# A change to a kernel

A Trainium2 kernel in Tile for eight cores. Each change is traced through the code before it is run; then its result is given, and at the end why.

## The inputs

From the reference program:

~~~python
kernel_name = 'mk_adj_preln_d2_adj_r2_4a18cd'
_drawn_inputs = setup_float32
def setup_float32(seed: int=0):
    np.random.seed(seed)
    _w = jnp.asarray
    def _rec_inputs():
        import jax
        import jax.numpy as jnp
        _gk = jax.random.key(0)
        x = -0.0005207 + 1.001 * jax.random.normal(jax.random.fold_in(_gk, 1), (2048, 256), jnp.float32)
        _w = (1.0 + jnp.arange(2048, dtype=jnp.float32)) ** (-0.5)
        _w = _w / _w.mean()
        _pij = jnp.clip(0.0078125 * _w[:, None] * _w[None, :], 0.0, 1.0)
        _a = jax.random.uniform(jax.random.fold_in(_gk, 2), (2048, 2048)) < _pij
        _af = _a.astype(jnp.float32)
        adj = _af
        return (x, adj)
    x, adj = _rec_inputs()
    def _L0_gnn_setup():
        import jax, jax.numpy as jnp
        import numpy as np
        N = 2048
        INPUT_DIM = 256
        KEY_DIM = 64
        OUT_DIM = 256
        N_HEADS = 8
        IDENTITY_BIAS = 0.01
        MASK_VAL = 1e+16
        def _xavier(key, shape, gain=np.sqrt(2.0)):
            std = gain * np.sqrt(2.0 / (shape[-2] + shape[-1]))
            return jax.random.normal(key, shape, dtype=jnp.float32) * np.float32(std)
        key = jax.random.key(0)
        kx, ka, kk, kq, kv, ko = jax.random.split(key, 6)
        node_matrix = jax.random.normal(kx, (N, INPUT_DIM), dtype=jnp.float32)
        adjacency_matrix = jax.random.bernoulli(ka, 0.01, (N, N)).astype(jnp.float32)
        Wks = _xavier(kk, (N_HEADS, INPUT_DIM, KEY_DIM))
        Wqs = _xavier(kq, (N_HEADS, INPUT_DIM, KEY_DIM))
        Wvs = _xavier(kv, (N_HEADS, INPUT_DIM, KEY_DIM))
        Wo = _xavier(ko, (N_HEADS, KEY_DIM, OUT_DIM))
        return {'node_matrix': node_matrix, 'adjacency_matrix': adjacency_matrix, 'Wks': Wks, 'Wqs': Wqs, 'Wvs': Wvs, 'Wo': Wo}
    _L0_gnn_all = _L0_gnn_setup()
    _L0_gnn_in = {k: v for k, v in _L0_gnn_all.items() if k in ('Wks', 'Wqs', 'Wvs', 'Wo')}
    del _L0_gnn_all
    def _L1_gnn_setup():
        import jax, jax.numpy as jnp
        import numpy as np
        EPS = 1e-08
        key = jax.random.key(0)
        k1, k2, k3, k4 = jax.random.split(key, 4)
        N, IN, OUT = (4096, 256, 256)
        x = jax.random.normal(k1, (N, IN), dtype=jnp.float32)
        adj = jax.random.uniform(k2, (N, N), dtype=jnp.float32)
        W = jax.random.normal(k3, (OUT, IN), dtype=jnp.float32) * (1.0 / np.sqrt(IN))
        b = jax.random.normal(k4, (OUT,), dtype=jnp.float32) * 0.01
        return {'x': x, 'adj': adj, 'W': W, 'b': b}
    _L1_gnn_all = _L1_gnn_setup()
    _L1_gnn_in = {k: v for k, v in _L1_gnn_all.items() if k in ('W', 'b')}
    del _L1_gnn_all
    return {'x': x, 'adj': adj, 'L0_gnn_Wks': _L0_gnn_in['Wks'], 'L0_gnn_Wqs': _L0_gnn_in['Wqs'], 'L0_gnn_Wvs': _L0_gnn_in['Wvs'], 'L0_gnn_Wo': _L0_gnn_in['Wo'], 'L1_gnn_W': _L1_gnn_in['W'], 'L1_gnn_b': _L1_gnn_in['b']}
def setup_float32(seed=0):
    import zlib
    import numpy as np
    out = dict(_drawn_inputs(seed))
    spreads = {}
    factors = {'L1_gnn_b': 8.0}
    for name, (base, spread) in spreads.items():
        noise = np.random.default_rng([zlib.crc32(name.encode()), seed]).standard_normal(out[name].shape)
        drawn = base * np.exp(spread * noise) if base else spread * noise
        out[name] = jnp.asarray(drawn.astype(out[name].dtype))
    for name, factor in factors.items():
        out[name] = (out[name] * factor).astype(out[name].dtype)
    return out
def setup_inputs():
    return {k: jnp.asarray(v).astype(jnp.bfloat16) for k, v in setup_float32(0).items()}
~~~

## The kernel

This version passes the check below. Parts that the changes do not touch are left out, as marked.

~~~python
import math
import concourse.bass as bass
from concourse import mybir
BF = mybir.dt.bfloat16
F32 = mybir.dt.float32
ACT = mybir.ActivationFunctionType
ALU = mybir.AluOpType
GROUPS = [list(range(8))]
N, D, H, KD = 2048, 256, 8, 64
# ... lines 10 to 16 stand in the diff
    return {"x": (rows, None), "adj": (rows, None)}
def kernel(tc, ins, outs):
    nc = tc.nc
    out = outs[0]
    x_d, adj_d = ins["x"], ins["adj"]
    wk_d, wq_d, wv_d, wo_d = (ins["L0_gnn_" + k] for k in ("Wks", "Wqs", "Wvs", "Wo"))
    w_d, b_d = ins["L1_gnn_W"], ins["L1_gnn_b"]
    pid = nc.vector.partition_id()
    nc.scalar.preload_act_table_set("natural_log_exp_and_others")
    with (
        tc.sbuf_pool(name="const", bufs=1) as cp,
        tc.sbuf_pool(name="work", bufs=3) as wp,
        tc.psum_pool(name="psum", bufs=1) as pp,
    ):
        kr = [cp.tile([128, 8, ROWS], BF, name=f"kr{i}") for i in range(NP)]
        vr = [cp.tile([128, 8, VC], BF, name=f"vr{i}") for i in range(NP)]
        hr = [cp.tile([128, 8, D + 2], BF, name=f"hr{i}") for i in range(2)]
        recs = cp.tile([128, 2, NP, 2], F32, name="recs")
        ones = cp.tile([128, 1], BF, name="ones")
        half = cp.tile([128, 1], F32, name="half")
        orr = [cp.tile([128, 8, D], BF, name=f"orr{i}") for i in range(2)]
        shared = [*kr, *vr, *hr, *orr]
        x_sb = cp.tile([128, 2, 2, D], BF, name="x_sb")
        wl = {nm: cp.tile([128, H, 2 * KD], BF, name="w" + nm) for nm in "kqv"}
        lnd = cp.tile([128, 4], F32, name="lnd")
        wl2 = {nm: cp.tile([128, 2, 2 * KD], BF, name="w2" + nm) for nm in "kq"}
        wr = {nm: [cp.tile([128, 2, n], BF, name=f"r{nm}{n}") for n in (128, 384)] for nm in "kq"}
        adj_sb = [cp.tile([128, N], BF, name=f"adj{t}") for t in range(2)]
        wo_sb = cp.tile([128, NP, 2, D], BF, name="wo_sb")
        wo_mean = cp.tile([128, NP, 1], F32, name="wo_mean")
        ssq = cp.tile([128, 1], F32, name="ssq")
        w_sb = cp.tile([128, 2, D], BF, name="w_sb")
        b_sb = cp.tile([128, D], BF, name="b_sb")
        zeros = cp.tile([128, 128], BF, name="zeros")
# ... lines 51 to 53 left out
        ks = [cp.tile([128, ROWS], BF, name=f"ks{i}") for i in range(NP)]
        vs = cp.tile([128, NP, 2, 2, VW], BF, name="vs")
        qs = [cp.tile([128, 2, 128], BF, name=f"qs{c}") for c in range(NP)]
        hn = cp.tile([128, 2, D], BF, name="hn")
        hT = [cp.tile([128, 2, 128], BF, name=f"hT{t}") for t in range(2)]
        AT = [cp.tile([128, 16, 128], BF, name=f"AT{t}") for t in range(2)]
# ... lines 60 to 64 left out
        wT = cp.tile([128, 2, D], BF, name="wT")
        xb = cp.tile([128, 2, D], F32, name="xb")
        def load_w(nm, src, eng, h0, h1):
            dst = wl2[nm] if h1 == 2 else wl[nm]
            eng.dma_start(out=dst[:, 0:h1 - h0, :], in_=src[h0:h1, :, :].rearrange("h (p i) k -> p h (i k)", i=2))
        def reorder_w(nm, part, eng):
            src, n = ((wl2[nm], 2), (wl[nm], 6))[part]
            eng.tensor_copy(out=wr[nm][part][:].rearrange("p i (h k) -> p h i k", h=n),
                            in_=src[:, 0:n, :].rearrange("p h (i k) -> p h i k", i=2))
        def load_adj(t):
            nc.sync.dma_start(out=adj_sb[t][:], in_=adj_d[t * 128:(t + 1) * 128, :])
        def hold(t):
            nc.gpsimd.memset(t, 0.0)
        def layernorm_stats(src, name):
            st = wp.tile([128, 6], F32, name="st" + name)
            nc.vector.bn_stats(st[:], src)
            mv = wp.tile([128, 2], F32, name="mv" + name)
            nc.vector.bn_aggr(mv[:], st[:])
            return mv
        def rsqrt(dst, src, eps_ap):
# ... lines 85 to 91 stand in the diff
            own = bass.ds(pid * ROWS + t * 128, 128)
            nc.vector.tensor_tensor(out=adjm[:, own], in0=adjm[:, own], in1=ident[:], op=ALU.max)
            nc.vector.tensor_scalar(out=bias[:], in0=adjm[:], scalar1=-1.0, scalar2=1e16, op0=ALU.add, op1=ALU.mult)
            eye = wp.tile([128, 128], F32, name="slow_eye", bufs=1)
            nc.vector.tensor_scalar_mul(out=eye[:], in0=ident[:], scalar1=0.01)
            nc.vector.tensor_tensor(out=bias[:, own], in0=bias[:, own], in1=eye[:], op=ALU.add)
            x1 = pp.tile([128, D], F32, name="slow_x1", tag="tr")
            nc.tensor.matmul(x1[:], ident[:], x_sb[:, t, 0, :], start=True, stop=False)
            for c in range(NP):
                att = wp.tile([128, 2, KD], BF, name="slow_att")
# ... lines 102 to 108 stand in the diff
                        cols = slice(512 * j, 512 * j + 512)
                        nc.vector.scalar_tensor_tensor(out=S[:, cols], in0=ps[:], scalar=KD ** -0.5, in1=bias[:, cols],
                                                       op0=ALU.mult, op1=ALU.add)
                    top = wp.tile([128, 1], F32, name="slow_top")
                    nc.vector.tensor_reduce(out=top[:], in_=S[:], axis=mybir.AxisListType.X, op=ALU.max)
                    neg = wp.tile([128, 1], F32, name="slow_neg")
                    nc.vector.tensor_scalar_mul(out=neg[:], in0=top[:], scalar1=-1.0)
                    p = wp.tile([128, N], BF, name="slow_p", bufs=1)
# ... lines 117 to 123 stand in the diff
                    a = pp.tile([128, VW], F32, name="slow_av", tag="av")
                    for kt in range(16):
                        o = ((kt % 2) * 2 + hh) * VW
                        nc.tensor.matmul(a[:], pT[:, kt, :], vr[c][:, kt // 2, o:o + VW], start=kt == 0, stop=kt == 15)
# ... lines 128 to 134 stand in the diff
                nc.tensor.matmul(x1[:], attT[:], wo_sb[:, c, 0, :], start=False, stop=c == 3)
            mv = layernorm_stats(x1[:], "s")
            ln = wp.tile([128, 1], F32, name="slow_ln")
            nc.scalar.activation(ln[:], mv[:, 1:2], ACT.Ln, bias=eps[:, 0:1])
            sc = wp.tile([128, 1], F32, name="slow_rs")
            nc.scalar.activation(sc[:], ln[:], ACT.Exp, scale=-0.5, bias=lnd[:, 2 + t:3 + t])
            xm = wp.tile([128, D], F32, name="slow_xm")
            nc.vector.tensor_scalar(out=xm[:], in0=x1[:], scalar1=mv[:, 0:1], scalar2=0.0, op0=ALU.subtract, op1=ALU.max)
# ... lines 143 to 153 stand in the diff
            gather(hr[t], h1[:])
            nc.vector.tensor_tensor(out=xb[:, t, :], in0=x1[:], in1=b_sb[:], op=ALU.add)
        with (
            tc.collective(replica_groups=GROUPS, shared_outs=[t[:] for t in shared], sems=len(shared)) as cc,
            tc.manual_schedule(),
        ):
            sem = {id(t): s for t, s in zip(shared, cc.sems)}
# ... lines 161 to 168 stand in the diff
            load_w("k", wk_d, nc.scalar, 0, 2)
            load_w("q", wq_d, nc.scalar, 0, 2)
            load_adj(0)
            load_w("k", wk_d, nc.sync, 2, 8)
            load_w("v", wv_d, nc.scalar, 0, 8)
            nc.gpsimd.memset(ones[:], 1.0)
            nc.gpsimd.memset(half[:], -0.5)
            nc.gpsimd.memset(minus[:], -1.0)
            nc.vector.memset(eps[:, 0:1], 1e-5)
            nc.vector.memset(eps[:, 1:2], 1e-8)
            nc.gpsimd.memset(ident[:], 0.0)
            nc.gpsimd.affine_select(out=ident[:], in_=ident[:], compare_op=ALU.not_equal, fill=1.0, base=0,
                                    pattern=[[-1, 128]], channel_multiplier=1)
            nc.vector.memset(zeros[:], 0.0)
            nc.gpsimd.memset(vs[:], 1.0)
            nc.gpsimd.tensor_scalar(out=eyeb[:], in0=ident[:], scalar1=math.exp(0.01), scalar2=0.0, op0=ALU.mult, op1=ALU.add)
            mvs = [layernorm_stats(x_sb[:, t, 0, :], f"a{t}") for t in range(2)]
            rss = []
            for t in range(2):
                rs = wp.tile([128, 1], F32, name=f"rs{t}")
                rsqrt(rs[:], mvs[t][:, 1:2], eps[:, 0:1])
                rss.append(rs)
            for t in range(2):
# ... lines 192 to 205 stand in the diff
                                         hT[t][:, i, :], start=i == 0, stop=i == 1)
                return ps
            def project_k(c, eng):
                ps = project("k", c)
                if eng is nc.scalar:
                    eng.copy(ks[c][:], ps[:])
                else:
                    eng.tensor_copy(out=ks[c][:], in_=ps[:])
            def project_q(c):
# ... lines 215 to 221 stand in the diff
                for j in range(pieces):
                    dst, src = AT[t][:, k0 + j * m:k0 + (j + 1) * m, :], ps[:, j * m:(j + 1) * m, :]
                    if eng is nc.scalar:
                        eng.copy(dst, src)
                    else:
                        eng.tensor_copy(out=dst, in_=src)
            def diagonal(t):
                return AT[t][:, bass.ds(pid * 2 + t, 1), :]
            def patch_adj(t):
                nc.vector.tensor_copy(out=raw[:, t:t + 1, :], in_=diagonal(t))
                nc.vector.tensor_tensor(out=diagonal(t), in0=raw[:, t:t + 1, :], in1=eyeb[:].unsqueeze(1), op=ALU.max)
# ... lines 233 to 239 stand in the diff
                return ps
            def store_v(ps, t, eng):
                dst, src = vs[:, :, t, :, 0:KD], ps[:].rearrange("p (c h) k -> p c h k", c=NP)
                if eng is nc.scalar:
                    eng.copy(dst, src)
                else:
                    eng.tensor_copy(out=dst, in_=src)
            def send_v(c):
                gather(vr[c], vs[:, c, :, :, :].rearrange("p t h w -> p (t h w)"))
            def send_k(c):
                gather(kr[c], ks[c][:])
            def count_degrees(t):
                ps = pp.tile([128, 1], F32, name="dg", tag="tr")
                for kt in range(16):
                    nc.tensor.matmul(ps[:], AT[t][:, kt, :], ones[:], start=kt == 0, stop=False)
                nc.tensor.matmul(ps[:], delta[:, t, :], minus[:], start=False, stop=True)
                return ps
            def store_degrees(t, ps):
                nc.vector.tensor_copy(out=deg[:, t:t + 1], in_=ps[:])
            reorder_w("q", 0, nc.vector)
            project_k(0, nc.scalar)
            send_k(0)
            hold(wl["q"][0:1, 0, 0:1])
            load_w("q", wq_d, nc.sync, 2, 8)
            transpose_adj(0, 0, 8, nc.scalar)
            reorder_w("k", 1, nc.vector)
            project_q(0)
# ... lines 267 to 312 stand in the diff
                                         start=kt == 0 and hh == 0, stop=kt == 15, skip_group_check=True)
            def reciprocals(t, c):
                nc.vector.reciprocal(recs[:, t, c, :].unsqueeze(2), av[t, c][:, :, KD:VW])
            def scale_att(t, c, eng):
                a = av.pop((t, c))
                rec = recs[:, t, c, :]
                att = wp.tile([128, 2, KD], BF, name="att")
                if eng is nc.scalar:
                    for hh in range(2):
                        eng.activation(att[:, hh, :], a[:, hh, 0:KD], ACT.Copy, scale=rec[:, hh:hh + 1])
                else:
                    eng.tensor_tensor(out=att[:], in0=a[:, :, 0:KD], in1=rec.unsqueeze(2).broadcast_to([128, 2, KD]), op=ALU.mult)
                atT[t, c] = att
            def normalise(t, c):
                reciprocals(t, c)
# ... lines 328 to 334 stand in the diff
                    eng.copy(attT[:], tp[:])
                else:
                    eng.tensor_copy(out=attT[:], in_=tp[:])
                atT[t, c] = attT
            def project_out(t, cs, part=0):
                if t not in wo:
                    wo[t] = pp.tile([128, t + 1, D], F32, name="wo", tag="av" if t else "tr")
                if t == 1 and cs[0] == 0:
                    nc.tensor.matmul(wo[t][:, part, :], ident[:], x_sb[:, t, part, :], start=part == 1, stop=False, skip_group_check=True)
                for c in cs:
                    nc.tensor.matmul(wo[t][:, part, :], atT[t, c][:], wo_sb[:, c, part, :], start=t == 0 and c == 0, stop=c == 3,
                                     skip_group_check=True)
# ... lines 347 to 353 stand in the diff
                for c in cs:
                    for d in range(2):
                        nc.tensor.matmul(xT[t][:, d, :], wo_sb[:, c, 1, d * 128:(d + 1) * 128], atT[t, c][:], start=False, stop=c == 3,
                                         skip_group_check=True)
            def relu_first():
                xm = wp.tile([128, D], BF, name="xm0")
# ... lines 360 to 366 stand in the diff
                nc.scalar.copy(xm[:], ps[:])
                xT[0] = xm
            def relu_rows(t):
                xm = wp.tile([128, 2, 128], BF, name="xm")
# ... lines 371 to 377 stand in the diff
            def keep_rows():
                x1 = cp.tile([128, D], F32, name="x1")
                nc.vector.tensor_tensor(out=x1[:], in0=wo[0][:, 0, :], in1=x_sb[:, 0, 0, :], op=ALU.add)
                wo[0] = x1
            def row_stats(t):
                row[t] = layernorm_stats(wo[t][:], "b")
            def row_scale(t):
                sc = wp.tile([128, 1], F32, name="sc1")
                if t == 0:
                    mv = row[0]
                    ve = wp.tile([128, 1], F32, name="ve")
                    nc.gpsimd.tensor_tensor(out=ve[:], in0=mv[:, 1:2], in1=eps[:, 0:1], op=ALU.add)
                    nc.gpsimd.tensor_tensor(out=ve[:], in0=ve[:], in1=half[:], op=ALU.pow)
                    nc.gpsimd.tensor_tensor(out=sc[:], in0=ve[:], in1=dis[:, 0:1], op=ALU.mult)
                else:
                    sq = wp.tile([128, D], F32, name="sq")
                    nc.scalar.activation(sq[:], wo[1][:, 1, :], ACT.Square, accum_out=ssq[:])
                    ln = wp.tile([128, 1], F32, name="lnv")
                    nc.scalar.activation(ln[:], ssq[:], ACT.Ln, bias=eps[:, 0:1], scale=1.0 / D)
                    nc.scalar.activation(sc[:], ln[:], ACT.Exp, scale=-0.5, bias=lnd[:, 2 + t:3 + t])
                row[t] = sc
            cnts = {}
            def row_counts(t):
                h1 = wp.tile([128, D + 2], BF, name="h1")
                nc.vector.memset(h1[:, D + 1:D + 2], 0.0)
                low = wp.tile([128, 8], F32, name="low")
                rec = recs[:, t, :, :].rearrange("p c h -> p (c h)")
                nc.vector.tensor_scalar(out=low[:], in0=rec, scalar1=1e20, scalar2=None, op0=ALU.is_lt)
                good = wp.tile([128, 8], F32, name="good")
                nc.vector.scalar_tensor_tensor(out=good[:], in0=rec, scalar=1e-30, in1=low[:], op0=ALU.is_gt, op1=ALU.mult,
                                               accum_out=h1[:, D:D + 1])
                cnts[t] = h1
            def row_send(t):
                sc, h1 = row[t], cnts[t]
                if t == 0:
                    nc.scalar.activation(h1[:, 0:D], xT[t][:], ACT.Copy, scale=sc[:])
                else:
                    nc.vector.tensor_scalar_mul(out=h1[:, 0:D], in0=xT[t][:], scalar1=sc[:])
                gather(hr[t], h1[:])
            def restore(t):
                nc.vector.tensor_copy(out=diagonal(t), in_=raw[:, t:t + 1, :])
            def add_bias():
                nc.gpsimd.tensor_tensor(out=xb[:, 0, :], in0=wo[0][:], in1=b_sb[:], op=ALU.add)
                nc.vector.tensor_tensor(out=xb[:, 1, :], in0=wo[1][:, 0, :], in1=b_sb[:], op=ALU.add)
            def degree_scale(t):
                nc.gpsimd.tensor_tensor(out=lnd[:, t:t + 1], in0=deg[:, t:t + 1], in1=eps[:, 1:2], op=ALU.add)
                nc.gpsimd.tensor_tensor(out=dis[:, t:t + 1], in0=lnd[:, t:t + 1], in1=half[:], op=ALU.pow)
            def log_scales():
                nc.scalar.activation(lnd[:, 2:4], dis[:], ACT.Ln)
# ... lines 427 to 433 stand in the diff
            def transpose_w():
                ps = pp.tile([128, 2, D], BF, name="wtp", tag="tr")
                for o in range(2):
                    for d in range(2):
                        nc.tensor.transpose(ps[:, d, o * 128:(o + 1) * 128], w_sb[:, o, d * 128:(d + 1) * 128], ident[:])
                nc.vector.tensor_copy(out=wT[:], in_=ps[:])
            def centre_x():
                nc.vector.tensor_scalar(out=x_sb[:, 1, 1, :], in0=x_sb[:, 1, 0, :], scalar1=mvs[1][:, 0:1], scalar2=None,
                                        op0=ALU.subtract)
            def mean_wo(c):
                nc.vector.tensor_reduce(out=wo_mean[:, c, :], in_=wo_sb[:, c, 0, :], axis=mybir.AxisListType.X, op=ALU.add)
            def scale_mean():
                nc.vector.tensor_scalar(out=wo_mean[:], in0=wo_mean[:], scalar1=1.0 / D, scalar2=None, op0=ALU.mult)
            def centre_wo(cs):
                for c in cs:
                    nc.vector.tensor_scalar(out=wo_sb[:, c, 1, :], in0=wo_sb[:, c, 0, :], scalar1=wo_mean[:, c, :], scalar2=None,
                                            op0=ALU.subtract)
            extra = {}
            def at(s, *fns):
                extra.setdefault(s, []).extend(fns)
            def late_loads():
                hold(wo_sb[0:1, 0, 0, 0:1])
                nc.sync.dma_start(out=wo_sb[:, :, 0, :], in_=wo_d[:, :, :].rearrange("(c h2) k o -> (h2 k) c o", h2=2))
                hold(w_sb[0:1, 0, 0:1])
# ... lines 458 to 531 stand in the diff
            reciprocals(1, 3)
            scale_att(1, 3, nc.vector)
            transpose_att(1, 2, nc.scalar)
            row_send(0)
            log_scales()
            project_out(1, [0, 1], 1)
            project_out_transposed(1, [0])
            transpose_att(1, 3)
            restore(1)
            project_out_transposed(1, [1, 2])
            project_out(1, [2, 3], 1)
            project_out_transposed(1, [3])
            relu_rows(1)
            row_counts(1)
            row_scale(1)
            project_rows(1)
            project_out(1, [0, 1, 2, 3])
            row_send(1)
            add_bias()
            spread(0, 0, range(8))
            spread(0, 1, range(8))
            warm_up(3, ident[:], "tr")
            def finish(t, sums, send):
                ob = wp.tile([128, D], BF, name="ob")
                nc.vector.scalar_tensor_tensor(out=ob[:], in0=sums, scalar=dis[:, t:t + 1], in1=xb[:, t, :],
                                               op0=ALU.mult, op1=ALU.add)
                send(orr[t], ob[:])
            def store(t, eng):
                eng.dma_start(out=out[:, :].rearrange("(r t p) d -> t p r d", t=2, p=128)[t], in_=orr[t][:])
            for t in range(2):
                spread(1, t, range(8))
# ... lines 563 to 568 stand in the diff
            total = wp.tile([1, 1], F32, name="total")
            nc.vector.tensor_reduce(out=total[:], in_=cnt[0:1, :], axis=mybir.AxisListType.X, op=ALU.add)
            bad = wp.tile([1, 1], mybir.dt.int32, name="bad")
            nc.vector.tensor_scalar(out=bad[:], in0=total[:], scalar1=8.0 * N - 0.5, scalar2=None, op0=ALU.is_lt)
# ... lines 573 to 587 stand in the diff
                    store(it, nc.scalar)
~~~

## The check

Each version is built for the chip and then run in the instruction-level simulator with its race detector on. The run must end, and the outputs must be finite and agree with the reference within bounds. A version can fail by a data race, a semaphore race, a deadlock, NaN or inf, wrong values, a read of memory that it has not written, or a refusal by the build. The simulator fills memory that was never written with NaN and refuses most reads of bytes that still belong to an earlier tile. Tile gives a tile its slot at its first write; tiles of one tag take their slots in the order in which the code first writes them, while other ready work may be reordered; a deadlock over slots is found when the kernel is built. The race detector takes semaphore waits and drains, with what follows from them, as order. Queue order serves between TensorE's matmuls and transposes, except in the row-tile case below; on another engine it does not order a compute instruction's write after an earlier compute instruction's read, whatever the distance. It also counts as data races, when nothing orders them, two engines on one PSUM bank and 32-partition quadrant, reads included; two matmuls from different row tiles of one tiling mode into one bank and quadrant; and two Pool instructions in which different Q7 cores both read or both write the same 16 partitions, the cores being counted from each operand's start partition. A wait on an engine's compute instruction covers its earlier compute instructions. Most reads of SBUF or PSUM bytes last written under another tensor's name are refused, padding included.

## Change 1, to the kernel above

~~~diff
--- before.py
+++ after.py
@@ -10,7 +10,7 @@
 ROWS = 256
 NP = 4
 VW = KD + 1
-POOL_MASKS = (5, 7, 10, 12, 15, 17, 20, 22, 24, 27)
+POOL_MASKS = range(3, 20)
 VC = 2 * 2 * VW
 def input_shard_spec():
     rows = ("core_a", "core_b", "hbm")
@@ -85,7 +85,7 @@
             ln = wp.tile(list(src.shape), F32, name="ln")
             nc.scalar.activation(ln[:], src, ACT.Ln, bias=eps_ap)
             nc.scalar.activation(dst, ln[:], ACT.Exp, scale=-0.5)
-        def slow_rows(t, gather):
+        def slow_rows(t, gather, sp):
             bias = wp.tile([128, N], F32, name="slow_bias", bufs=1)
             adjm = wp.tile([128, N], BF, name="slow_adj", bufs=1)
             nc.vector.tensor_copy(out=adjm[:], in_=adj_sb[t][:])
@@ -102,7 +102,7 @@
                 for hh in range(2):
                     S = wp.tile([128, N], F32, name="slow_s", bufs=1)
                     for j in range(4):
-                        ps = pp.tile([128, 512], F32, name="slow_sc", tag="sc", bufs=3)
+                        ps = sp.tile([128, 512], F32, name="slow_sc", tag="six", bufs=3)
                         r = slice(hh * 64, hh * 64 + 64)
                         nc.tensor.matmul(ps[:], qs[c][r, t, :], kr[c][r, 2 * j:2 * j + 2, :].rearrange("p r q -> p (r q)"),
                                          start=True, stop=True, tile_position=(hh * 64, 0))
@@ -117,7 +117,7 @@
                     nc.scalar.activation(p[:], S[:], ACT.Exp, bias=neg[:])
                     pT = wp.tile([128, 16, 128], BF, name="slow_pt", bufs=1)
                     for g in range(2):
-                        tp = pp.tile([128, 8, 128], BF, name="slow_tp", tag="sc", bufs=3)
+                        tp = sp.tile([128, 8, 128], BF, name="slow_tp", tag="six", bufs=3)
                         for k in range(8):
                             nc.tensor.transpose(tp[:, k, :], p[:, (8 * g + k) * 128:(8 * g + k + 1) * 128], ident[:])
                         nc.vector.tensor_copy(out=pT[:, 8 * g:8 * g + 8, :], in_=tp[:])
@@ -128,7 +128,7 @@
                     rec = wp.tile([128, 1], F32, name="slow_rec")
                     nc.vector.reciprocal(rec[:], a[:, KD:VW])
                     nc.vector.tensor_scalar_mul(out=att[:, hh, :], in0=a[:, 0:KD], scalar1=rec[:])
-                tp = pp.tile([128, 128], BF, name="slow_atp", tag="sc", bufs=3)
+                tp = sp.tile([128, 128], BF, name="slow_atp", tag="six", bufs=3)
                 nc.tensor.transpose(tp[:], att[:].rearrange("p h k -> p (h k)"), ident[:])
                 attT = wp.tile([128, 128], BF, name="slow_attT")
                 nc.vector.tensor_copy(out=attT[:], in_=tp[:])
@@ -143,11 +143,11 @@
             h1 = wp.tile([128, D + 2], BF, name="slow_h1")
             nc.vector.memset(h1[:, D:D + 2], 0.0)
             nc.vector.tensor_scalar_mul(out=hn[:, t, :], in0=xm[:], scalar1=sc[:])
-            tp = pp.tile([128, 2, 128], BF, name="slow_htp", tag="sc", bufs=3)
+            tp = sp.tile([128, 2, 128], BF, name="slow_htp", tag="six", bufs=3)
             for d in range(2):
                 nc.tensor.transpose(tp[:, d, :], hn[:, t, d * 128:(d + 1) * 128], ident[:])
             nc.vector.tensor_copy(out=hT[t][:], in_=tp[:])
-            hw = pp.tile([128, D], F32, name="slow_hw", tag="sc", bufs=3)
+            hw = sp.tile([128, D], F32, name="slow_hw", tag="six", bufs=3)
             for d in range(2):
                 nc.tensor.matmul(hw[:], hT[t][:, d, :], wT[:, d, :], start=d == 0, stop=d == 1)
             nc.vector.tensor_copy(out=h1[:, 0:D], in_=hw[:])
@@ -161,8 +161,15 @@
             def gather(dst, src):
                 inc = cc.remote_dma_broadcast_einops(dst[:], src, remote_sem=sem[id(dst)], repeat="R p f -> S p R f")
                 cc.wait_inc(sem[id(dst)], inc, acquire=[dst[:]])
+            banks = []
+            def open_banks(name):
+                scope = tc.psum_pool(name=name, bufs=1)
+                banks[:] = scope.__enter__(), scope
+            def close_banks():
+                banks[1].__exit__(None, None, None)
+            open_banks("early")
             def warm_up(n, src, tag):
-                ps = pp.tile([128, 128], F32, name="warm", tag=tag, bufs=3 if tag == "sc" else 1)
+                ps = (pp if tag == "tr" else banks[0]).tile([128, 128], F32, name="warm", tag=tag)
                 for _ in range(n):
                     nc.tensor.matmul(ps[:], src, src, start=True, stop=True)
             nc.sync.dma_start(out=x_sb[:, :, 0, :], in_=x_d[:, :].rearrange("(t p) d -> p t d", p=128))
@@ -192,14 +199,14 @@
                 nc.vector.tensor_scalar(out=hn[:, t, :], in0=x_sb[:, t, 0, :], scalar1=mvs[t][:, 0:1], scalar2=rss[t][:],
                                         op0=ALU.subtract, op1=ALU.mult)
             reorder_w("k", 0, nc.vector)
-            warm_up(30, zeros[:], "sc")
+            warm_up(30, zeros[:], "b2")
             for t in range(2):
-                hp = pp.tile([128, 2, 128], BF, name="hp", tag="sc", bufs=3)
+                hp = banks[0].tile([128, 2, 128], BF, name="hp", tag=f"b{t}")
                 for i in range(2):
                     nc.tensor.transpose(hp[:, i, :], hn[:, t, i::2], ident[:])
                 nc.vector.tensor_scalar_max(out=hT[t][:], in0=hp[:], scalar1=0.0)
             def project(nm, c):
-                ps = pp.tile([128, ROWS], F32, name="pj" + nm, tag="av" if nm == "k" or c == 2 else "tr")
+                ps = pp.tile([128, ROWS], F32, name="pj" + nm, tag="av" if (nm, c) in (("k", 0), ("k", 1), ("k", 3), ("q", 2)) else "tr")
                 for t in range(2):
                     for i in range(2):
                         nc.tensor.matmul(ps[:, t * 128:(t + 1) * 128], wr[nm][c > 0][:, i, max(c - 1, 0) * 128:max(c, 1) * 128],
@@ -215,7 +222,7 @@
                 ps = project("q", c)
                 nc.vector.tensor_copy(out=qs[c][:], in_=ps[:].rearrange("p (t q) -> p t q", t=2))
             def transpose_adj(t, k0, n, eng, pieces=1):
-                ps = pp.tile([128, n, 128], BF, name="tp", tag="tr" if t else "sc", bufs=1 if t else 3)
+                ps = (pp if t else banks[0]).tile([128, n, 128], BF, name="tp", tag="tr" if t else f"b{3 + k0 // 8}")
                 for k in range(n):
                     nc.tensor.transpose(ps[:, k, :], adj_sb[t][:, (k0 + k) * 128:(k0 + k + 1) * 128], ident[:])
                 m = n // pieces
@@ -233,7 +240,7 @@
             def patch_delta(t):
                 nc.vector.tensor_tensor(out=delta[:, t:t + 1, :], in0=diagonal(t), in1=raw[:, t:t + 1, :], op=ALU.subtract)
             def project_v(t, tag):
-                ps = pp.tile([128, H, KD], F32, name="vp", tag=tag, bufs=3 if tag == "sc" else 1)
+                ps = pp.tile([128, H, KD], F32, name="vp", tag=tag)
                 for i in range(2):
                     nc.tensor.matmul(ps[:], hT[t][:, i, :], wl["v"][:, :, i * KD:(i + 1) * KD],
                                      start=i == 0, stop=i == 1)
@@ -267,46 +274,58 @@
             transpose_adj(0, 8, 8, nc.vector)
             project_k(1, nc.scalar)
             store_v(project_v(0, "tr"), 0, nc.scalar)
-            vp1 = project_v(1, "sc")
+            vp1 = project_v(1, "av")
             patch_adj(0)
             store_v(vp1, 1, nc.vector)
             send_k(1)
             send_v(0)
-            hold(adj_sb[1][0:1, 0:1])
-            load_adj(1)
             patch_delta(0)
-            steps = [(t, c, g) for t in range(2) for c in range(NP) for g in range(4)]
+            units = [(c, kt) for c in range(NP) for kt in range(16)]
+            steps = [(0, units[:4])] + [(0, units[u:u + 6]) for u in range(4, 64, 6)]
+            steps += [(1, units[u:u + 6]) for u in range(0, 64, 6)]
+            LAST = len(steps) - 1
             P, av, atT, wo = {}, {}, {}, {}
             def pieces(s):
-                return [slice(0, 4)] if s < 31 else [slice(0, 2), slice(2, 4)]
+                return [slice(0, len(steps[s][1]))] if s < LAST else [slice(0, 2), slice(2, 4)]
+            def runs(s):
+                by = {}
+                for k, (c, kt) in enumerate(steps[s][1]):
+                    by.setdefault(c, []).append(k)
+                return [(c, ks_) for c, ks_ in by.items()]
             def scores(s):
-                t, c, g = steps[s]
-                ps = pp.tile([128, 2, 4, 128], F32, name="sc", tag="sc", bufs=3)
-                for k in range(4):
-                    kt = 4 * g + k
+                t, us = steps[s]
+                ps = banks[0].tile([128, 2, 6, 128], F32, name="sc", tag="sc", bufs=2)
+                for k, (c, kt) in enumerate(us):
                     for hh in range(2):
                         r = slice(hh * 64, hh * 64 + 64)
                         nc.tensor.matmul(ps[:, hh, k, :], kr[c][r, kt // 2, (kt % 2) * 128:(kt % 2) * 128 + 128], qs[c][r, t, :],
                                          start=True, stop=True, tile_position=(hh * 64, 0))
-                p = wp.tile([128, 2, 4, 128], BF, name="p", bufs=12)
+                p = wp.tile([128, 2, 6, 128], BF, name="p", bufs=8)
                 for k in pieces(s):
                     nc.scalar.activation(p[:, :, k], ps[:, :, k], ACT.Exp, scale=KD ** -0.5)
                 P[s] = p
             def mask(s):
-                t, c, g = steps[s]
+                t, us = steps[s]
                 p = P[s]
-                m = AT[t][:, 4 * g:4 * g + 4, :].unsqueeze(1).broadcast_to([128, 2, 4, 128])
-                for k in pieces(s):
-                    eng = nc.gpsimd if s in POOL_MASKS else nc.vector
-                    eng.tensor_tensor(out=p[:, :, k], in0=p[:, :, k], in1=m[:, :, k], op=ALU.mult)
-            def values(s):
-                t, c, g = steps[s]
-                p = P.pop(s)
-                if g == 0:
-                    av[t, c] = pp.tile([128, 2, VW], F32, name="av", tag="tr" if (t, c) == (1, 3) else "av")
-                a = av[t, c]
-                for k in range(4):
-                    kt = 4 * g + k
+                if s in POOL_MASKS:
+                    n = 2 if us[0][1] == 14 else 4
+                    parts = [(slice(0, n), n == 4), (slice(n, 6), n == 2)]
+                else:
+                    parts = [(k, True) for k in pieces(s)]
+                for k, dve in parts:
+                    n = k.stop - k.start
+                    kt = us[k.start][1]
+                    m = AT[t][:, kt:kt + n, :].unsqueeze(1).broadcast_to([128, 2, n, 128])
+                    (nc.vector if dve else nc.gpsimd).tensor_tensor(out=p[:, :, k], in0=p[:, :, k], in1=m, op=ALU.mult)
+            def values(s, c):
+                t, us = steps[s]
+                p = P[s]
+                for k, (cu, kt) in enumerate(us):
+                    if cu != c:
+                        continue
+                    if kt == 0:
+                        av[t, c] = pp.tile([128, 2, VW], F32, name="av", tag="tr" if (t, c) == (1, 3) else "av")
+                    a = av[t, c]
                     for hh in range(2):
                         o = ((kt % 2) * 2 + hh) * VW
                         nc.tensor.matmul(a[:, hh, :], p[:, hh, k, :], vr[c][:, kt // 2, o:o + VW],
@@ -328,7 +347,7 @@
                 scale_att(t, c, nc.vector)
             def transpose_att(t, c, eng=nc.vector):
                 last = t == 1 and c >= 2
-                tp = pp.tile([128, 128], BF, name="atp", tag="sc" if last else "tr", bufs=3 if last else 1)
+                tp = (banks[0] if last else pp).tile([128, 128], BF, name="atp", tag=f"b{c + 1}" if last else "tr")
                 nc.tensor.transpose(tp[:], atT[t, c][:].rearrange("p h k -> p (h k)"), ident[:])
                 attT = wp.tile([128, 128], BF, name="attT", bufs=5)
                 if eng is nc.scalar:
@@ -347,7 +366,7 @@
             xT, row = {}, {}
             def project_out_transposed(t, cs):
                 if t not in xT:
-                    xT[t] = pp.tile([128, 2, 128], F32, name="xT", tag="sc", bufs=3)
+                    xT[t] = banks[0].tile([128, 2, 128], F32, name="xT", tag="b2")
                     for d in range(2):
                         nc.tensor.matmul(xT[t][:, d, :], x_sb[:, t, 1, d * 128:(d + 1) * 128], ident[:], start=d == 0, stop=False,
                                          skip_group_check=True)
@@ -360,7 +379,7 @@
                 nc.gpsimd.tensor_scalar(out=xm[:], in0=wo[0][:], scalar1=row[0][:, 0:1], scalar2=0.0, op0=ALU.subtract, op1=ALU.max)
                 xT[0] = xm
             def transpose_first():
-                ps = pp.tile([128, 2, 128], BF, name="xtp", tag="sc", bufs=3)
+                ps = banks[0].tile([128, 2, 128], BF, name="xtp", tag="b0")
                 for d in range(2):
                     nc.tensor.transpose(ps[:, d, :], xT[0][:, d * 128:(d + 1) * 128], ident[:])
                 xm = wp.tile([128, 2, 128], BF, name="xm")
@@ -371,7 +390,7 @@
                 nc.vector.tensor_scalar_max(out=xm[:], in0=xT[t][:], scalar1=0.0)
                 xT[t] = xm
             def project_rows(t):
-                hw = pp.tile([128, D], F32, name="hw", tag="sc", bufs=3)
+                hw = banks[0].tile([128, D], F32, name="hw", tag="b5" if t else "b1")
                 for d in range(2):
                     nc.tensor.matmul(hw[:], xT[t][:, d, :], wT[:, d, :], start=d == 0, stop=d == 1)
                 xT[t] = hw
@@ -427,7 +446,7 @@
             G = {}
             def spread(kh, it, Rs):
                 if it not in G:
-                    G[it] = pp.tile([128, D], F32, name="gps", tag="sc", bufs=3)
+                    G[it] = banks[0].tile([128, D], F32, name="gps", tag=f"b{3 * it}")
                 for R in Rs:
                     nc.tensor.matmul(G[it][:], AT[it][:, 2 * R + kh, :], hr[kh][:, R, 0:D],
                                      start=kh == 0 and R == 0, stop=kh == 1 and R == 7)
@@ -458,74 +477,72 @@
                 nc.sync.dma_start(out=w_sb[:], in_=w_d[:, :].rearrange("(t p) d -> p t d", p=128))
                 hold(b_sb[0:1, 0:1])
                 nc.sync.dma_start(out=b_sb[:], in_=b_d[:].unsqueeze(0).broadcast_to([128, D]))
+            def load_second():
+                hold(adj_sb[1][0:1, 0:1])
+                load_adj(1)
             at(0, lambda: project_k(2, nc.vector), lambda: send_k(2), lambda: send_v(1), lambda: reorder_w("q", 1, nc.vector))
-            at(1, lambda: project_k(3, nc.vector))
-            at(2, lambda: project_q(1), lambda: send_k(3), lambda: send_v(2), lambda: send_v(3), late_loads)
-            at(9, centre_x)
+            at(0, lambda: project_k(3, nc.vector))
+            at(1, lambda: project_q(1), lambda: send_k(3), load_second, lambda: send_v(2), lambda: send_v(3), late_loads)
+            at(2, lambda: project_q(2))
+            at(3, lambda: store_degrees(0, count_degrees(0)))
+            at(4, lambda: project_q(3))
+            at(5, centre_x)
+            for j in range(4):
+                at((9, 10, 11, 11)[j], lambda j=j: transpose_adj(1, 4 * j, 4, nc.vector))
+            at(11, lambda: degree_scale(0))
+            at(12, lambda: patch_second(), transpose_w)
             for c in range(NP):
-                at(18 + c, lambda c=c: mean_wo(c))
-            at(17, transpose_w)
-            at(21, scale_mean, lambda: last_degrees())
-            at(22, lambda: centre_wo([0, 1]))
-            at(24, lambda: centre_wo([2, 3]))
-            at(4, lambda: project_q(2))
-            at(5, lambda: store_degrees(0, count_degrees(0)))
-            at(6, lambda: project_q(3))
-            for j in range(4):
-                at((10, 11, 13, 14)[j], lambda j=j: transpose_adj(1, 4 * j, 4, nc.vector))
+                at(12 + c, lambda c=c: mean_wo(c))
+            at(14, lambda: patch_delta(1), lambda: last_degrees())
+            at(15, scale_mean)
+            at(16, lambda: centre_wo([0, 1]))
+            at(17, lambda: centre_wo([2, 3]))
             def patch_second():
                 patch_adj(1)
             def last_degrees():
                 store_degrees(1, count_degrees(1))
             def when(s):
-                n = s + (7 if s < 4 else 6 if s < 24 else 5 if s < 26 else 4 if s < 28 else 3 if s < 31 else 2)
-                return n + 1 if s % 4 == 0 and 0 < s < 28 else n + (s == 28)
-            at(17, lambda: degree_scale(0))
-            order = {}
-            for s in range(32):
-                order.setdefault(when(s), []).append(s)
-            order_done = {v for n, vs in order.items() if n < 31 for v in vs}
-            for t in range(2):
-                for c in range(NP):
-                    e = when(16 * t + 4 * c + 3)
-                    if t == 1 and c >= 2:
+                return s + (5 if s < 3 else 4 if s < 15 else 3)
+            todo = {}
+            for s in range(LAST + 1):
+                for j, (c, _) in enumerate(runs(s)):
+                    todo.setdefault(when(s) + j, []).append((s, c))
+            for s in range(LAST + 1):
+                t, us = steps[s]
+                for c, kt in us:
+                    if kt != 15 or (t == 1 and c >= 2):
                         continue
+                    e = when(s)
                     extra.setdefault(e, []).insert(0, lambda t=t, c=c: normalise(t, c))
-                    if (t, c) != (1, 1):
-                        at(e + 2, lambda t=t, c=c: transpose_att(t, c))
-                    if c == 3:
-                        at(e + 3, lambda: project_out(0, [0, 1, 2, 3]))
-                        at(e + 4, keep_rows)
-                        at(e + 7, lambda: row_stats(0))
-            at(16, patch_second)
-            at(20, lambda: patch_delta(1))
-            for s in range(31):
+                    at(e + 1, lambda t=t, c=c: transpose_att(t, c))
+                    if (t, c) == (0, 3):
+                        at(e + 2, lambda: project_out(0, [0, 1, 2, 3]), keep_rows)
+                        at(e + 4, lambda: row_stats(0))
+            close_banks()
+            open_banks("scores")
+            for s in range(LAST + 1):
                 scores(s)
-                if s == 30:
-                    scores(31)
-                for v in order.get(s, ()):
-                    values(v)
+                for v in sorted(todo.pop(s, ())):
+                    values(*v)
                 for f in extra.get(s, ()):
                     f()
                 if s >= 2:
                     mask(s - 2)
+            close_banks()
+            open_banks("late")
+            rest = sorted(v for vs_ in todo.values() for v in vs_)
+            reciprocals(1, 2)
+            mask(LAST - 1)
+            mask(LAST)
             relu_first()
             row_scale(0)
             degree_scale(1)
-            mask(29)
-            transpose_att(1, 1)
-            for v in range(24, 28):
-                if v not in order_done:
-                    values(v)
-            reciprocals(1, 2)
-            mask(30)
-            mask(31)
-            values(28)
+            for v in rest[:-2]:
+                values(*v)
             transpose_first()
-            values(29)
+            values(*rest[-2])
             scale_att(1, 2, nc.scalar)
-            values(30)
-            values(31)
+            values(*rest[-1])
             project_rows(0)
             row_counts(0)
             restore(0)
@@ -563,6 +580,7 @@
                 finish(t, G[t][:], gather)
             for t in range(2):
                 store(t, nc.sync)
+            close_banks()
             cnt = pp.tile([128, 8], F32, name="cnt", tag="tr")
             for t in range(2):
                 nc.tensor.matmul(cnt[0:1, :], ones[:], hr[t][:, :, D], start=t == 0, stop=t == 1)
@@ -573,15 +591,18 @@
         ET = mybir.EngineType
         flag = nc.values_load(bad[0:1, 0:1], engines=(ET.PE, ET.DVE, ET.Activation, ET.Pool, ET.SP), min_val=0, max_val=1)
         with tc.If(flag != 0, preferred_fallthrough_block=False):
-            with tc.collective(replica_groups=GROUPS, shared_outs=[t[:] for t in (*hr, *orr)], sems=4) as cc:
+            with (
+                tc.collective(replica_groups=GROUPS, shared_outs=[t[:] for t in (*hr, *orr)], sems=4) as cc,
+                tc.psum_pool(name="slow", bufs=1) as sp,
+            ):
                 sem = {id(t): q for t, q in zip((*hr, *orr), cc.sems)}
                 def gather(dst, src):
                     inc = cc.remote_dma_broadcast_einops(dst[:], src, remote_sem=sem[id(dst)], repeat="R p f -> S p R f")
                     cc.wait_inc(sem[id(dst)], inc, acquire=[dst[:]])
                 for t in range(2):
-                    slow_rows(t, gather)
+                    slow_rows(t, gather, sp)
                 for it in range(2):
-                    gs = pp.tile([128, D], F32, name="gps", tag="sc", bufs=3)
+                    gs = sp.tile([128, D], F32, name="gps", tag="six", bufs=3)
                     for kt in range(16):
                         nc.tensor.matmul(gs[:], AT[it][:, kt, :], hr[kt % 2][:, kt // 2, 0:D], start=kt == 0, stop=kt == 15)
                     finish(it, gs[:], gather)
~~~

### Trace

1. The diff, in its order:
- `POOL_MASKS` becomes `range(3, 20)`.
- `slow_rows` takes `sp` and moves from tag `sc` to tag `six`, 3 slots.
- `open_banks`/`close_banks` give three successive PSUM pools beside `pp`: early, scores, late.
- Startup tiles move to `b0` to `b4`, and `project`/`project_v` change tags.
- Steps become 22 groups of up to 6 units. The score tile becomes `[128, 2, 6, 128]` F32 in 2 slots, and `p` becomes `[128, 2, 6, 128]` BF in 8 slots.
- `mask` splits between Vector and Pool, and `values` runs per (s, c).
- Tail tiles go to late tags `b0` to `b5`.
- The `at` schedule, `when` and the tail order are rewritten, and the second adjacency load moves to step 1.
- `close_banks()` precedes `cnt`, and the slow branch opens its own pool.

2. Is there PSUM space? `pp` holds `av` and `tr`, one bank each: `[128, H, KD]` F32 is 2048 bytes. Early adds `b0` to `b4`; `[128, 8, 128]` BF is 2048 bytes, so 5 banks, total 7. Scores: 2*6*128*4 = 6144 bytes = 3 banks, times 2 = 6, total 8. Late uses `b0` to `b5`, total 8. Slow uses 3, total 5. Everything fits exactly.

3. SBUF for `p`: it was 2048 * 12 = 24576 bytes per partition and is now 3072 * 8 = 24576. No growth.

4. Step lists. t=0: step 0 has units 0..3, and steps 1..10 have 6 each, starting at 4, 10, 16, ..., 58. t=1: steps 11..20 have 6 each, and step 21 has units 60..63. `LAST` is 21. All 128 (t, c, kt) triples occur once.

5. Does `mask` pick the right adjacency columns where a step crosses two heads? Step 5 starts at unit 28, kt 12: n = 4 gives kt 12..15, then 0..1. Step 13 is the same. Step 16 starts at unit 30, kt 14: n = 2 gives 14..15, then 0..3. The steps outside the range (0, 1, 2, 20, 21) start at kt 0, 4, 10, 6 and 12 and cross nothing. Pool operands are `p` and `AT`, both SBUF, hence legal, and the two parts touch disjoint slices. The masks are right.

6. Can `values` run before its mask, or a `p` slot be rewritten too early? `mask(s)` is issued at loop trip s+2. `values` is at s+5 for s < 3, s+4 below 15, then s+3, plus one for a second head. The slot of step s returns at s+8, after the latest use at s+5. At the end `rest` is (19,3), (20,3), (21,3). `mask(20)` and `mask(21)` are issued before it, and `mask(19)` in trip 21. This closes.

7. Is an accumulator reused too early under tag `av`? For (0,0), kt 15 is in step 2, `when` is 7, and `normalise` is at the front of `extra[7]`. Head 1 begins in step 3, whose values run at trip 7. There `values` precedes the extras: `for v in sorted(todo.pop(s, ())): values(*v)`. when(2) = 2+5 = 7 and when(3) = 3+4 = 7, so both are due in trip 7. Would (0,1)'s first matmul then come before the reading of (0,0), with one `av` slot?

8. Testing that: `values(2, 0)` closes head 0. `values(3, 1)` allocates a new `av` tile and writes it first, while the reciprocal and `scale_att` of head 0 are issued later. By the code, the new tile's first write needs the old tile's slot released by readers written after it. Recounting the condition: `return s + (5 if s < 3 else 4 if s < 15 else 3)` indeed gives 7 for both 2 and 3. Units of step 3: 4 + 6*2 = 16, so kt 0 of c 1 is first. The old tile is released only after its last accessor, `normalise(0, 0)`, which stands behind `values(3, 1)`.
 Under `tc.manual_schedule()` the exact slot rule is not printed. PE would wait for a Vector read of head 0; that read waits only on head 0's matmuls, earlier on PE. So engine queues alone form no cycle: Vector's `normalise(0,0)` precedes Vector's mask(5), and PE's wait is met by it. The matmuls of step 3 need `mask(3)`, issued in trip 5. A slot chosen at first write can be served by a release later in program text on another engine, so a deadlock is possible only if the builder demands text order. The printed lines do not decide that.

9. Other coincidences: when(14) = 18 and when(15) = 18. Step 14 holds units 18..23 (c 1) and step 15 units 24..29 (c 1), one head, so nothing collides. At step 5, head 2 goes to trip when+1 = 10, after `normalise(0,1)` in trip 9. Step 10 (units 58..63) ends (0,3) at 14; step 11 begins (1,0) at 15. These close.

10. Row tiles of the scores. The lines: `nc.tensor.matmul(ps[:, hh, k, :], ...)` with `tile_position=(hh * 64, 0)`, hh = 0 on rows 0..63 and hh = 1 on rows 64..127. Formerly each hh had 4*128*4 = 2048 bytes, exactly its own bank. Now hh 0 occupies bytes 0..3071 and hh 1 bytes 3072..6143. Does a bank hold both?
- k=0: hh 0 at 0 (bank 0); hh 1 at 3072 (bank 1).
- k=1: hh 0 at 512 (bank 0); hh 1 at 3584 (bank 1).
- k=2, 3: hh 0 in bank 0; hh 1 at 4096, 4608 (bank 2).
- k=4: hh 0 at 2048 (bank 1); hh 1 at 5120 (bank 2).
- k=5: hh 0 at 2560 (bank 1); hh 1 at 5632 (bank 2).
Bank 1 of each tile is written by row tile 64 at k = 0, 1 and by row tile 0 at k = 4, 5. All have 128 output partitions, so all four quadrants are shared.

11. Does anything order those two? Between them stand only the four matmuls of k = 2 and 3 on the same queue, no wait. The only reader, the `Exp`, comes after all twelve. The Trainium skill's PSUM page says different row tiles cannot access one bank at the same time and that software must synchronise them; error 1004 or wrong sums follow. Queue order is not accepted by the check across row tiles of one tiling mode in one bank and quadrant. Step 0, with four units, keeps hh 0 in bank 0 and hh 1 in banks 1 and 2 and is clean. Step 1, with six units, meets the conflict, and so do steps 2 to 20.

12. Late tags: `xtp` and G[0] share `b0`, `atp` and G[1] share `b3`; each earlier tile is read by a copy before the later one's first matmul. `cnt` uses `tr` after `close_banks()`, whose last readers are the `finish` calls. Nothing further.

13. Weighing: the bank shared by two row tiles occurs on every schedule from step 1 on, a PSUM bank race with no wait between. The slot order in step 8 could only surface earlier as a build deadlock and is uncertain. Forecast: the race detector reports a data race on the score tile's middle bank.

Verdict before the run: it fails with a data race (chance of passing: 7 in 100).

### Result

The version failed with a data race.

~~~text
concourse.bass_interp.WorkerRaceCondition: Worker process crashed during simulation: 2 (exit code 1), 3 (exit code 1), 4 (exit code 1), 5 (exit code 1), 6 (exit code 1), 7 (exit code 1), 8 (exit code 1)
Worker 2 raised bass_rust.PsumBankConflict: PSUM bank conflict (core 1): PE WRITE(sc_339) and the earlier PE WRITE(sc_339) both use PSUM bank 6, partitions 0-31, and nothing orders them: the earlier instruction is PE instruction #172 and engine PE is only synchronized with PE instructions through #132. PSUM collision: two Tensor Engine matmuls from different row tiles (stationary operands at SBUF partitions 64 and 0, tiling mode 64x128) write the same PSUM bank quadrant (partitions 0-127 and 0-127) without ordering. The PE array runs different row tiles of one tiling mode concurrently; on trn2 [cut]
Prior Instruction I-343 :  PE Matmult out=[dt.float32@sc_339_set+896:[[1536, 128], [1, 128]]] in=[dt.bfloat16@qs0_148_set+16384:[[256, 64], [1, 128]], dt.bfloat16@kr0_106_set+131712:[[2048, 64], [1, 128]]] start_tensor_calc=True stop_tensor_calc=True tile_size=(64, 128) tile_position=(64, 0) ldweights=False  layer=timed_kernel
Current Instruction I-348 :  PE Matmult out=[dt.float32@sc_339_set+512:[[1536, 128], [1, 128]]] in=[dt.bfloat16@qs0_148_set:[[256, 64], [1, 128]], dt.bfloat16@kr0_106_set+1024:[[2048, 64], [1, 128]]] start_tensor_calc=True stop_tensor_calc=True tile_size=(64, 128) tile_position=(0, 0) ldweights=False  layer=timed_kernel
Prior Instruction Traceback:
File "kernel.py", line 524, in kernel
scores(s)
File "kernel.py", line 301, in scores
nc.tensor.matmul(ps[:, hh, k, :], kr[c][r, kt // 2, (kt % 2) * 128:(kt % 2) * 128 + 128], qs[c][r, t, :],
~~~

## Trying a fix

Steps 10 and 11 found this. In `sc_339`, I-343 at +896 is head 1, k = 1, from partition 64; I-348 at +512 is head 0, k = 4, from partition 0. Both are in the tile's middle bank, bank 6. Each head needs a bank and a half, so every bank needs one head.

~~~diff
--- before.py
+++ after.py
@@ -281,53 +281,56 @@
             send_v(0)
             patch_delta(0)
-            units = [(c, kt) for c in range(NP) for kt in range(16)]
-            steps = [(0, units[:4])] + [(0, units[u:u + 6]) for u in range(4, 64, 6)]
-            steps += [(1, units[u:u + 6]) for u in range(0, 64, 6)]
+            units = [(c, g, hh) for c in range(NP) for g in range(4) for hh in range(2)]
+            steps = [(0, units[:2])] + [(0, units[u:u + 3]) for u in range(2, 32, 3)]
+            steps += [(1, units[u:u + 3]) for u in range(0, 32, 3)]
             LAST = len(steps) - 1
             P, av, atT, wo = {}, {}, {}, {}
             def pieces(s):
-                return [slice(0, len(steps[s][1]))] if s < LAST else [slice(0, 2), slice(2, 4)]
+                return [slice(0, len(steps[s][1]))] if s < LAST else [slice(0, 1), slice(1, 2)]
             def runs(s):
                 by = {}
-                for k, (c, kt) in enumerate(steps[s][1]):
+                for k, (c, g, hh) in enumerate(steps[s][1]):
                     by.setdefault(c, []).append(k)
                 return [(c, ks_) for c, ks_ in by.items()]
             def scores(s):
                 t, us = steps[s]
-                ps = banks[0].tile([128, 2, 6, 128], F32, name="sc", tag="sc", bufs=2)
-                for k, (c, kt) in enumerate(us):
-                    for hh in range(2):
+                ps = banks[0].tile([128, 3, 4, 128], F32, name="sc", tag="sc", bufs=2)
+                for i in range(4):
+                    for j, (c, g, hh) in enumerate(us):
+                        kt = 4 * g + i
                         r = slice(hh * 64, hh * 64 + 64)
-                        nc.tensor.matmul(ps[:, hh, k, :], kr[c][r, kt // 2, (kt % 2) * 128:(kt % 2) * 128 + 128], qs[c][r, t, :],
+                        nc.tensor.matmul(ps[:, j, i, :], kr[c][r, kt // 2, (kt % 2) * 128:(kt % 2) * 128 + 128], qs[c][r, t, :],
                                          start=True, stop=True, tile_position=(hh * 64, 0))
-                p = wp.tile([128, 2, 6, 128], BF, name="p", bufs=8)
+                p = wp.tile([128, 3, 4, 128], BF, name="p", bufs=8)
                 for k in pieces(s):
-                    nc.scalar.activation(p[:, :, k], ps[:, :, k], ACT.Exp, scale=KD ** -0.5)
+                    nc.scalar.activation(p[:, k], ps[:, k], ACT.Exp, scale=KD ** -0.5)
                 P[s] = p
             def mask(s):
                 t, us = steps[s]
                 p = P[s]
-                if s in POOL_MASKS:
-                    n = 2 if us[0][1] == 14 else 4
-                    parts = [(slice(0, n), n == 4), (slice(n, 6), n == 2)]
+                if len(us) == 3:
+                    n = 2 if us[0][2] == 0 else 1
+                    parts = [slice(0, n), slice(n, 3)]
                 else:
-                    parts = [(k, True) for k in pieces(s)]
-                for k, dve in parts:
+                    parts = pieces(s)
+                for k in parts:
                     n = k.stop - k.start
-                    kt = us[k.start][1]
-                    m = AT[t][:, kt:kt + n, :].unsqueeze(1).broadcast_to([128, 2, n, 128])
-                    (nc.vector if dve else nc.gpsimd).tensor_tensor(out=p[:, :, k], in0=p[:, :, k], in1=m, op=ALU.mult)
+                    g = us[k.start][1]
+                    m = AT[t][:, 4 * g:4 * g + 4, :].unsqueeze(1).broadcast_to([128, n, 4, 128])
+                    eng = nc.gpsimd if n == 1 and s in POOL_MASKS else nc.vector
+                    eng.tensor_tensor(out=p[:, k], in0=p[:, k], in1=m, op=ALU.mult)
             def values(s, c):
                 t, us = steps[s]
                 p = P[s]
-                for k, (cu, kt) in enumerate(us):
+                for j, (cu, g, hh) in enumerate(us):
                     if cu != c:
                         continue
-                    if kt == 0:
+                    if (g, hh) == (0, 0):
                         av[t, c] = pp.tile([128, 2, VW], F32, name="av", tag="tr" if (t, c) == (1, 3) else "av")
                     a = av[t, c]
-                    for hh in range(2):
+                    for i in range(4):
+                        kt = 4 * g + i
                         o = ((kt % 2) * 2 + hh) * VW
-                        nc.tensor.matmul(a[:, hh, :], p[:, hh, k, :], vr[c][:, kt // 2, o:o + VW],
+                        nc.tensor.matmul(a[:, hh, :], p[:, j, i, :], vr[c][:, kt // 2, o:o + VW],
                                          start=kt == 0 and hh == 0, stop=kt == 15, skip_group_check=True)
             def reciprocals(t, c):
@@ -510,6 +513,6 @@
             for s in range(LAST + 1):
                 t, us = steps[s]
-                for c, kt in us:
-                    if kt != 15 or (t == 1 and c >= 2):
+                for c, g, hh in us:
+                    if (g, hh) != (3, 1) or (t == 1 and c >= 2):
                         continue
                     e = when(s)
~~~

Each 2048-byte block `ps[:, j]` now holds one head's four key tiles, so one row tile per bank; a slot's next tile waits for the `Exp` reads. Still 22 steps, 3 banks and 3072 bytes of `p`, with the pair masks on Vector and the single ones on Pool. Head pairs end in the same steps as before. The first accumulator write still has head 0 and key tile 0. The chief risk is a fault later in the schedule that this one hid. Chance of passing: 77 in 100.

The patched version passed the check.

The run bears out one row tile per bank within a score tile; the patched version was not run on a chip. The patch cures the fault and keeps the 22 steps and both engines for masks. It gives up single-instruction masks at steps 1, 2 and 20, and the last step is split by head. "the single ones on Pool" is false outside `POOL_MASKS`: at steps 1, 2, 20 and 21 they are on Vector. No further place to mend shows.

## Why change 1 failed

The Trainium skill's PSUM page gives the deciding rule: different row tiles may not access one bank at the same time, and software must order them. Queue order does not serve there. Before the change, `[128, 2, 4, 128]` F32 gave each `hh` exactly 2048 bytes, its own bank.

The skill reports error 1004 for such writes at four or more columns, and these have 128. Whether writes separated by four matmuls overlap on a chip was not run and is unclear.

The trace in hindsight. The forecast was right, by the right cause. Steps 10 and 11 decided it, and both hold.

Step 8 left the slot order open, resting on unprinted builder behaviour. The failing version was built and reached simulation, so no slot deadlock was found. The patched version keeps `values(3, 1)` ahead of `normalise(0, 0)` in trip 7 and passed, so the check accepts that order.

To carry over. When a change regroups a PSUM tile that matmuls of different row tiles fill, recount each row tile's bytes against 2048-byte bank boundaries. A stride that is not a whole number of banks can put two row tiles into one bank.
